# A change to a kernel

A Trainium2 kernel in raw Bass. Each change is traced through the code before it is run; then its result is given, and at the end why.

## The inputs

From the reference program:

~~~python
kernel_name = 'mk_seq_postln_d2_jaxref_r8_07a1cf'
~~~

The reference program's inputs, by name, type and shape:

~~~text
L0_attn_x: float32 [2, 1024, 128]
L0_attn_mask: bool [256, 256]
L0_attn_Wq: float32 [128, 128]
L0_attn_Wk: float32 [128, 128]
L0_attn_Wv: float32 [128, 128]
L0_attn_Wout: float32 [128, 128]
L0_ffn_wqkv: float32 [2, 128, 1536]
L0_ffn_q_scale: float32 [2, 64]
L0_ffn_k_scale: float32 [2, 64]
L0_ffn_wo: float32 [2, 512, 128]
L0_ffn_ln_g: float32 [2, 128]
L0_ffn_ln_b: float32 [2, 128]
L0_ffn_w1: float32 [2, 128, 682]
L0_ffn_b1: float32 [2, 682]
L0_ffn_w2: float32 [2, 341, 128]
L0_ffn_b2: float32 [2, 128]
L1_attn_Wq: float32 [2, 128, 128]
L1_attn_Wk: float32 [128, 128]
L1_attn_Wv: float32 [128, 128]
L1_attn_Wo: float32 [128, 256]
L1_ffn_gate_w: float32 [128, 8]
L1_ffn_fc_w: float32 [8, 128, 512]
L1_ffn_proj_w: float32 [8, 512, 128]
~~~

## The kernel

This version passes the check below. Parts that the changes do not touch are left out, as marked.

~~~python
import concourse.bass as bass
from concourse import mybir
from contextlib import ExitStack
F32 = mybir.dt.float32
F32R = mybir.dt.float32r
BF16 = mybir.dt.bfloat16
ALU = mybir.AluOpType
ACTF = mybir.ActivationFunctionType
AXX = mybir.AxisListType.X
P = 128
D = 128
NB = 2
SEQ = 1024
TPB = SEQ // P
NT = NB * TPB
BANK = 512
NEG = -3.3895313892515355e38
LOCAL_NEG = -1e30
EPS = 1e-5
H0, DH0 = 16, 8
GH = 4
NG = H0 // GH
STRIP = 32
QK_ROWS = 3 * DH0
AUG = QK_ROWS + 2
DEPTH = 2
H1, DH1 = 8, 64
INNER = H1 * DH1
WIN = 64
HID = int(D * 4 * 2 / 3)
HCH = -(-HID // 3)
HIDC = [min(HCH, HID - c * HCH) for c in range(3)]
BLK = WIN
SPAN = WIN + BLK
KEYS = WIN + P
QK_SCALE = 8.0
NKV, HS = 2, 128
NE, FF, TOPK = 8, 4 * D, 2
FCH = FF // P
CHUNK = 512
TPC = CHUNK // P
class Flow:
    def __init__(self, eng):
        self.eng, self.past, self.steps = eng, {}, 0
    def wait_ge(self, sem, value):
        if value > self.past.get(id(sem), 0):
            self.past[id(sem)] = value
            self.eng.wait_ge(sem, value)
    def up(self):
        self.steps += 1
        return 1
def program(nc, T):
    ctx = ExitStack()
    with ctx:
        def sb(name, shape, dt=F32):
            return ctx.enter_context(nc.sbuf_tensor(name, shape, dt))
        def sem(name):
            return ctx.enter_context(nc.semaphore(name))
        mm, tr = nc.tensor.matmul, nc.tensor.transpose
        vec, act, gps, sync = nc.vector, nc.scalar, nc.gpsimd, nc.sync
        psum = ctx.enter_context(nc.psum_tensor("psum", [P, 8, BANK], F32))
        bank = [psum[:, i, :] for i in range(8)]
# ... lines 63 to 72 left out
        stat = [sb(f"stat{i}", [P, 10]) for i in range(4)]
# ... lines 74 to 76 left out
        def lw(name, shape, dt=F32):
            return local_weights.enter_context(nc.sbuf_tensor(name, shape, dt))
# ... lines 79 to 87 left out
        def rb(name, shape, dt=F32):
            return region.enter_context(nc.sbuf_tensor(name, shape, dt))
        HALVES, QT = SEQ // BANK, BANK // P
# ... lines 91 to 103 left out
        PROBS = 12
# ... lines 105 to 110 left out
        UNITS = [(b, g, half) for b in range(NB) for g in range(NG) for half in range(HALVES)]
        PER = GH * QT
        SLOTS = len(UNITS) * PER
        LEAD, PVLAG, BEGIN = PER + 3, 3, -2
        END = SLOTS + LEAD + 22
        TURN = (0, 1, 2, 3)
        soon, later = {}, {}
        def at(table, slot, *use):
            table.setdefault(slot, []).append(use)
# ... lines 120 to 139 left out
        SOON = [use for slot in range(BEGIN, END) for use in soon.get(slot, ())]
        LATER = [use for slot in range(BEGIN, END) for use in later.get(slot, ())]
        sturn = {use: k for k, use in enumerate(SOON)}
        lturn = {use: k for k, use in enumerate(LATER)}
        A_OVER = len(LATER)
# ... lines 145 to 161 left out
        def rows_ready(eng, G, count):
            if G:
                eng.wait_ge(ld_q[G % 3], q_in[G])
            else:
                eng.wait_ge(a_qk, count)
        def tensor_a(pe):
            def open_soon(use):
                k = sturn[use]
                if k >= 3:
                    pe.wait_ge(a_act, k - 2)
                    if SOON[k - 3][0] == "qk":
                        pe.wait_ge(a_qk, SOON[k - 3][2] + 1)
                return bank[4 + k % 3]
            def open_later(use):
                k = lturn[use]
                if k >= 2:
                    pe.wait_ge(a_dve, k - 1)
                return bank[2 * (k % 2)], bank[2 * (k % 2) + 1]
            def values(c):
                u, kt = divmod(c, TPB)
                b, g, half = UNITS[u]
                pe.wait_ge(a_oT, u)
                pe.wait_ge(a_zero, 1)
                pe.wait_ge(p_ones, b + 1)
                pe.wait_ge(a_act, sturn["v", b, kt // 4] + 1)
                for hh in range(GH):
                    t = GH * c + hh
                    pe.wait_ge(a_act, sturn["s", t] + 1)
                    mm(bank[7][hh * STRIP:hh * STRIP + DH0 + 1, :], vaug[b][:, kt, g * GH + hh, :], probs[t % PROBS][:, :],
                       start=(kt == 0), stop=(kt == TPB - 1)).then_inc(a_pv, 1)
            def score(t):
                u, r = divmod(t, 2 * PER)
                b, g, half = UNITS[u]
                kt, hh = divmod(r, GH)
                out = open_soon(("s", t))
                pe.wait_ge(a_act, sturn["shift", u] + 1)
                mm(out, alone[u // 2 % 2][:, hh, kt * P:(kt + 1) * P], shifted[u % 2][:, :], start=True, stop=True).then_inc(a_soon, 1)
# ... lines 199 to 349 left out
        def vector_a(dv):
# ... lines 351 to 360 left out
            for slot in range(0, END + 5):
                for use in later.get(slot, ()):
# ... lines 363 to 365 left out
                    if use[0] == "max":
# ... lines 367 to 371 left out
                        if r == PER - 1:
# ... lines 373 to 375 left out
                            hi, lo = (nmax[u % 2][:, :, :, c] for c in (QK_ROWS, QK_ROWS + 1))
                            vec.tensor_scalar(hi, mx[u % 2][:, :, :], -1.0, None, ALU.mult).then_inc(v_own, dv.up())
                            dv.wait_ge(v_own, dv.steps)
                            vec.scalar_tensor_tensor(lo, mx[u % 2][:, :, :], -1.0, hi.bitcast(F32), ALU.mult,
                                                     ALU.subtract).then_inc(a_neg, 1)
                    elif use[0] == "z":
                        b, g, half = UNITS[use[1]]
# ... lines 383 to 389 left out
                        vec.tensor_tensor(zz, o[:, :, :, 0:DH0],
                                          rden[:, :, :].unsqueeze(3).to_broadcast([P, QT, GH, DH0]), ALU.mult).then_inc(a_dve, 1)
                    elif use[0] == "zo":
                        b, i = use[1:]
                        xs = x[:, b * TPB + 4 * i:b * TPB + 4 * i + 4, :].rearrange("p t d -> p (t d)")
                        vec.scalar_tensor_tensor(xs, xs, 2.0, out, ALU.mult, ALU.add).then_inc(a_dve, 1)
                for use in later.get(slot - 1, ()):
                    if use[0] == "zo" and use[1] == 0:
                        dv.wait_ge(a_dve, lturn[use] + 1)
                        for t in range(4 * use[2], 4 * use[2] + 4):
                            st = stat[t % 4]
                            vec.bn_stats(st[:, 0:6], x[:, t, :]).then_inc(v_own, dv.up())
                            dv.wait_ge(v_own, dv.steps)
                            vec.bn_aggr(st[:, 6:8], st[:, 0:6]).then_inc(v_own, dv.up())
                            dv.wait_ge(v_own, dv.steps)
                            vec.tensor_scalar(st[:, 9:10], st[:, 7:8], EPS, None, ALU.add).then_inc(a_eps, 1)
                for use in later.get(slot - 3, ()):
                    if use[0] == "zo" and use[1] == 0:
                        for t in range(4 * use[2], 4 * use[2] + 4):
                            dv.wait_ge(a_rstd, t + 1)
                            vec.tensor_scalar(x[:, t, :], x[:, t, :], stat[t % 4][:, 6:7], stat[t % 4][:, 8:9],
                                              ALU.subtract, ALU.mult).then_inc(a_ln, 1)
        def fold_tables(gp):
            half = DH1 // 2
            for l in range(DEPTH):
                gp.wait_ge(ld_rot[l], 16)
                gp.wait_ge(ld_layer[l], 16 * 17)
                for j in range(2):
                    c, s, g = 2 * j, 2 * j + 1, scales[l][:, j, :]
                    for tab, lo, src in ((c, 0, g[:, 0:half]), (c, half, g[:, half:]), (s, 0, g[:, half:]),
                                         (s, half, g[:, 0:half])):
                        gps.tensor_tensor(rot[l][:, tab, :, lo:lo + half], rot[l][:, tab, :, lo:lo + half],
                                          src.unsqueeze(1).to_broadcast([P, TPB, half]),
                                          ALU.mult).then_inc(p_fold, 1)
        def normals(gp):
            gp.wait_ge(p_half, 1)
            for i in range(TPB):
                gp.wait_ge(a_eps, i + 1)
                gps.tensor_tensor(stat[i % 4][:, 8:9], stat[i % 4][:, 9:10], minus_half[:, 0:1],
                                  ALU.pow).then_inc(a_rstd, 1)
        def gpsimd_a(gp):
            gps.memset(minus_half[:, :], -0.5).then_inc(p_half, 1)
            for i in range(2):
                gps.memset(alone[i][:, :, :].bitcast(F32), 0.0).then_inc(p_zero, 1)
            for b in range(NB):
                gps.memset(vaug[b][:, :, :, DH0:DH0 + 1], 1.0).then_inc(p_ones, 1)
            for i in range(1, 3):
                gps.memset(qrows[i][:, :].bitcast(F32), 0.0).then_inc(p_zero, 1)
            for b in range(NB):
                for i in range(4):
                    j, cols = 1 - i // 2, slice(i % 2 * BANK, (i % 2 + 1) * BANK)
                    gp.wait_ge(a_act, sturn["all", b, i] + 1)
                    gps.tensor_tensor(all_lo[:, j, cols], raw[i % 2][:, :], all_hi[:, j, cols].bitcast(F32),
                                      ALU.subtract).then_inc(p_lo, 1)
                if b:
                    normals(gp)
                else:
                    fold_tables(gp)
        def first_strips(sp):
            sp.wait_ge(p_zero, 2)
            rows_ready(sp, 0, 2)
            for hh in range(GH):
                rows = slice(hh * STRIP, (hh + 1) * STRIP)
                sync.dma_start(alone[0][rows, hh, :].bitcast(F32), krows[rows, :].bitcast(F32)).then_inc(ld_alone[0], 16)
            for hh in range(GH):
                rows = slice(hh * STRIP + QK_ROWS, (hh + 1) * STRIP)
                sync.dma_start(alone[1][rows, hh, :].bitcast(F32), krows[rows, :].bitcast(F32)).then_inc(ld_alone[1], 16)
# ... lines 457 to 480 left out
            def rows_of_x(b, i):
                t0 = b * TPB + 4 * i
                sync.dma_start(x[:, t0:t0 + 4, :],
                               T["x"][b, 4 * i * P:4 * (i + 1) * P].rearrange("(t p) d -> p t d", p=P)).then_inc(
                                   ld_x[2 * b + i], 16)
# ... lines 486 to 527 left out
        RS, RV, RR, RH = 4, 5, 3, 3
# ... lines 529 to 539 left out
        hS = [rb(f"f_h{i}", [P, D]) for i in range(RH)]
        zrow = rb("f_zero", [1, D // 2])
        nn = [rb(f"f_n{i}", [P, D]) for i in range(2)]
# ... lines 543 to 545 left out
        TILES = [(b, l, j) for b in range(NB) for l in range(DEPTH) for j in range(TPB)]
        N = len(TILES)
        ROUNDS = N + 7
        def tile(n):
            b, l, j = TILES[n]
            return b, l, j, b * TPB + j
        def last(n):
            return min(n, N)
        va_in, va_sum, h_in, h_sum = [], [0] * RV, [], [0] * RH
        for n in range(N):
            va_sum[n % RV] += 16 * (2 if TILES[n][2] else 1)
            va_in.append(va_sum[n % RV])
            h_sum[n % RH] += 16 * 2
            h_in.append(h_sum[n % RH])
        b_xT, b_h, b_q, b_k, b_v = sem("b_xT"), sem("b_h"), sem("b_q"), sem("b_k"), sem("b_v")
        b_sqq, b_sqk, b_rotq, b_rotk = sem("b_sqq"), sem("b_sqk"), sem("b_rotq"), sem("b_rotk")
# ... lines 562 to 569 left out
        ld_va = [sem(f"ld_va{i}") for i in range(RV)]
        ld_h = [sem(f"ld_h{i}") for i in range(RH)]
        ld_edge = [sem(f"ld_edge{i}") for i in range(RH)]
        f_eps, f_rstd = sem("f_eps"), sem("f_rstd")
        f_n, f_nTT, f_nT, f_g, f_a = sem("f_n"), sem("f_nTT"), sem("f_nT"), sem("f_g"), sem("f_a")
        f_gelu, f_u, f_w2, f_res = sem("f_gelu"), sem("f_u"), sem("f_w2"), sem("f_res")
        y_eps, y_rstd, y_out = sem("y_eps"), sem("y_rstd"), sem("y_out")
        def tensor_b(pe, after):
            XT, WO, NN, W2 = (slice(i * P, (i + 1) * P) for i in range(4))
            def turn_x(n):
                b, l, j, t = tile(n)
                if l:
                    pe.wait_ge(f_res, n - TPB + 1)
                else:
                    pe.wait_ge(a_ln, t + 1)
                pe.wait_ge(f_res, max(n - 5, 0))
                pe.wait_ge(b_res, max(n - 4, 0))
                tr(bank[7][:, XT], x[:, t, :], ident[:, :]).then_inc(b_xT, 1)
            def project_v(n):
                b, l, j, t = tile(n)
                pe.wait_ge(b_oTc, max(n - 3, 0))
                mm(bank[4], hTa[b][:, j * P:(j + 1) * P], wqkv[l][:, 2 * INNER:], start=True, stop=True).then_inc(b_v, 1)
            def project_q(n):
                b, l, j, t = tile(n)
                pe.wait_ge(b_h, n + 1)
                pe.wait_ge(ld_layer[l], 16 * 17)
                pe.wait_ge(b_qTc, max(n - 1, 0))
                pe.wait_ge(b_sqq, n)
                pe.wait_ge(b_rotq, n)
                mm(bank[2], hTa[b][:, j * P:(j + 1) * P], wqkv[l][:, 0:INNER], start=True, stop=True).then_inc(b_q, 1)
            def project_k(n):
                b, l, j, t = tile(n)
                pe.wait_ge(b_kTc, max(n - 1, 0))
                pe.wait_ge(b_sqk, n)
                pe.wait_ge(b_rotk, n)
                mm(bank[3], hTa[b][:, j * P:(j + 1) * P], wqkv[l][:, INNER:2 * INNER], start=True,
                   stop=True).then_inc(b_k, 1)
            def turn_q(n):
                pe.wait_ge(b_sum, 2 * n + 1)
                pe.wait_ge(b_sqq, last(n + 2))
                pe.wait_ge(b_rotq, last(n + 2))
                for c in range(INNER // P):
                    done = tr(bank[2][:, c * P:(c + 1) * P], rr[n % RR][:, 0, c * P:(c + 1) * P], ident[:, :])
                done.then_inc(b_qTT, 1)
            def turn_k(n):
                pe.wait_ge(b_kn, n + 1)
                pe.wait_ge(b_sqk, last(n + 2))
                pe.wait_ge(b_rotk, last(n + 2))
                for c in range(INNER // P):
                    done = tr(bank[3][:, c * P:(c + 1) * P], rr[n % RR][:, 1, c * P:(c + 1) * P], ident[:, :])
                done.then_inc(b_kTT, 1)
            def masks(n):
                pe.wait_ge(b_exp, n)
                for hp in range(2):
                    mm(bank[hp], identb[:, :], local_mask[:, 0 if TILES[n][2] else 1, :, :].rearrange("p a k -> p (a k)"),
                       start=True, stop=False)
            def scores(n):
                b, l, j, t = tile(n)
                qb, kb = qT[n % 2], kT[n // TPB % 2]
                pe.wait_ge(b_qTc, n + 1)
                pe.wait_ge(b_kTc, n + 1)
                for p in range(H1 // 2):
                    for hp in range(2):
                        rows = slice(hp * DH1, (hp + 1) * DH1)
                        for m in range(P // BLK):
                            k0 = j * P + m * BLK
                            done = mm(bank[hp][m * BLK:(m + 1) * BLK, p * SPAN:(p + 1) * SPAN],
                                      qb[rows, p, m * BLK:(m + 1) * BLK], kb[rows, p, k0:k0 + SPAN],
                                      start=False, stop=(p == H1 // 2 - 1))
                done.then_inc(b_s, 1)
            def turn_p(n, hp):
                pe.wait_ge(b_div[hp], n + 1)
                pe.wait_ge((f_gelu, f_u)[hp], max(n - 1, 0))
                for p in range(H1 // 2):
                    done = tr(bank[5 + hp][:, p * P:(p + 1) * P], pp[hp][n % 2][:, p, :], ident[:, :])
                done.then_inc(b_pT[hp], 1)
            def values(n):
                pe.wait_ge(ld_va[n % RV], va_in[n])
                pe.wait_ge(b_vc, last(n + 4))
                for hp in range(2):
                    pe.wait_ge(b_pTd[hp], n + 1)
                for p in range(H1 // 2):
                    for m, v in enumerate((va[n % RV], vv[n % RV])):
                        for hp in range(2):
                            q0 = p * P + m * BLK
                            done = mm(bank[4][hp * DH1:(hp + 1) * DH1, q0:q0 + BLK], v[:, 2 * p + hp, :],
                                      pT[hp][n % 2][:, p, m * BLK:(m + 1) * BLK], start=True, stop=True)
                done.then_inc(b_o, 1)
            def out_proj(n):
                b, l, j, t = tile(n)
                pe.wait_ge(b_oTc, n + 1)
                pe.wait_ge(f_nT, n)
                for c in range(INNER // P):
                    done = mm(bank[7][:, WO], ooT[n % 2][:, c, :], wo[l][:, c, :], start=(c == 0),
                              stop=(c == INNER // P - 1))
                done.then_inc(b_wo, 1)
            def turn_n(n):
                pe.wait_ge(f_n, n + 1)
                pe.wait_ge(b_h, last(n + 6))
                tr(bank[7][:, NN], nn[n % 2][:, :], ident[:, :]).then_inc(f_nTT, 1)
            def up_proj(n, half):
                b, l, j, t = tile(n)
                pe.wait_ge(f_nT, n + 1)
                pe.wait_ge(b_pTd[half], last(n + 2))
                for c in range(3):
                    lo, w = (HID, 0)[half] + c * HCH, HIDC[c]
                    done = mm(bank[5 + half][0:w, c * P:(c + 1) * P], w1[l][:, lo:lo + w], nT[n % 2][:, :],
                              start=True, stop=True)
                done.then_inc((f_g, f_a)[half], 1)
            def down_proj(n):
                b, l, j, t = tile(n)
                pe.wait_ge(f_u, n + 1)
                pe.wait_ge(b_res, last(n + 2))
                for c in range(3):
                    w = HCH if c == 2 else HIDC[c]
                    done = mm(bank[7][:, W2], uT[n % 2][0:w, c, :], w2[l][0:w, c, :], start=(c == 0), stop=(c == 2))
                done.then_inc(f_w2, 1)
            pe.wait_ge(a_dve, A_OVER)
            turn_x(0)
            for r in range(ROUNDS):
                if 0 <= r - 2 < N:
                    turn_q(r - 2)
                if 0 <= r - 4 < N:
                    values(r - 4)
                if 0 <= r - 5 < N:
                    turn_n(r - 5)
                if 0 <= r - 2 < N:
                    masks(r - 2)
                    turn_k(r - 2)
                if 0 <= r - 4 < N:
                    out_proj(r - 4)
                if 0 <= r - 5 < N:
                    up_proj(r - 5, 0)
                if 0 <= r - 2 < N:
                    scores(r - 2)
                if 0 <= r - 5 < N:
                    up_proj(r - 5, 1)
                after(r, 0)
                if r < N:
                    project_q(r)
                if 0 <= r - 3 < N:
                    turn_p(r - 3, 0)
                if r < N:
                    project_k(r)
                    project_v(r)
# ... lines 715 to 722 left out
        def scalar_b(ac, after):
            half = D // 2
            ac.wait_ge(a_dve, A_OVER)
            def gelu(n):
                b, l, j, t = tile(n)
                ac.wait_ge(f_g, n + 1)
                for c in range(3):
                    w = HIDC[c]
                    done = act.activation(gl[n % 2][0:w, c, :], bank[5][0:w, c * P:(c + 1) * P], ACTF.Gelu,
                                          bias=b1[l][0:w, 3 + c:4 + c], scale=1.0)
                done.then_inc(f_gelu, 1)
            def square(n, part):
                ac.wait_ge((b_q, b_k)[part], n + 1)
                ac.wait_ge((b_ssq, b_clip)[part], n)
                act.square(sq[part][:, :], bank[2 + part]).then_inc((b_sqq, b_sqk)[part], 1)
            def attend(n, hp):
                for p in range(H1 // 2):
                    h = 4 * hp + p
                    done = act.activation(pp[hp][n % 2][:, p, :], bank[hp][:, p * SPAN:(p + 1) * SPAN], ACTF.Exp,
                                          bias=mxl[n % 2][:, h:h + 1], scale=ss[n % RS][:, 2 * p + hp:2 * p + hp + 1],
                                          accum_out=rdl[n % 2][:, h:h + 1])
                return done
            def turned_x(n):
                b, l, j, t = tile(n)
                ac.wait_ge(b_xT, n + 1)
                ac.wait_ge(b_zero, 1)
                act.copy(hTa[b][0:half, j * P:(j + 1) * P], bank[7][0:half, 0:P])
                act.copy(hTa[b][half:P, j * P + 1:(j + 1) * P + 1], bank[7][half:P, 0:P]).then_inc(b_h, 1)
            for r in range(ROUNDS):
# ... lines 752 to 772 left out
                if 0 <= n < N:
                    ac.wait_ge(b_max, n + 1)
                    ac.wait_ge(b_pT[1], max(n - 1, 0))
                    attend(n, 0)
                if r < N:
                    square(r, 0)
                    square(r, 1)
                    ac.wait_ge(b_v, r + 1)
                    ac.wait_ge(b_o, max(r - RV + 1, 0))
                    act.copy(vv[r % RV][:, :, :].rearrange("p h d -> p (h d)"), bank[4]).then_inc(b_vc, 1)
                after(r, 1)
                after(r, 2)
        def vector_b(dv, after):
            half = DH1 // 2
            def rotate(n, part):
# ... lines 788 to 791 left out
                def table(k, lo, w):
                    return rot[l][:, 2 * part + k, j, lo:lo + w].unsqueeze(1).to_broadcast([P, H1, w])
# ... lines 794 to 797 left out
                vec.tensor_tensor(a1, v, table(0, 0, DH1), ALU.mult)
                vec.tensor_tensor(a2[:, :, 0:half], v[:, :, half:], table(1, 0, half), ALU.mult)
                vec.tensor_tensor(a2[:, :, half:], v[:, :, 0:half], table(1, half, half),
                                  ALU.mult).then_inc((b_rotq, b_rotk)[part], 1)
            def squares(n, part):
                dv.wait_ge((b_sqq, b_sqk)[part], n + 1)
                dv.wait_ge(b_exp, max(n - RS + 1, 0))
                total = vec.reduce_sum(ss[n % RS][:, part * H1:(part + 1) * H1],
                                       sq[part][:, :].rearrange("p (h d) -> p h d", h=H1), AXX)
                if part:
                    total.then_inc(v_own, dv.up())
                else:
                    total.then_inc(b_ssq, 1)
            def clip(n):
                s = ss[n % RS][:, :]
                dv.wait_ge(v_own, dv.steps)
                vec.tensor_scalar(s, s, 1e-24, None, ALU.max).then_inc(b_clip, 1)
            def spread(src, st, done):
                vec.bn_stats(st[:, 0:6], src).then_inc(v_own, dv.up())
                dv.wait_ge(v_own, dv.steps)
                vec.bn_aggr(st[:, 6:8], st[:, 0:6]).then_inc(v_own, dv.up())
                dv.wait_ge(v_own, dv.steps)
                vec.tensor_scalar(st[:, 9:10], st[:, 7:8], EPS, None, ALU.add).then_inc(done, 1)
            def normal(dst, src, st):
                return vec.tensor_scalar(dst, src, st[:, 6:7], st[:, 8:9], ALU.subtract, ALU.mult)
            dv.wait_ge(a_dve, A_OVER)
            for i, v in enumerate(va):
                vec.memset(v[0:WIN, :, :], 0.0).then_inc(b_vzero, 1)
            def gated(n):
                b, l, j, t = tile(n)
                dv.wait_ge(f_a, n + 1)
                dv.wait_ge(f_gelu, n + 1)
                dv.wait_ge(b_zero, 2)
                for c in range(3):
                    w = HIDC[c]
                    done = vec.scalar_tensor_tensor(uT[n % 2][0:w, c, :], bank[6][0:w, c * P:(c + 1) * P],
                                                    b1[l][0:w, c:c + 1], gl[n % 2][0:w, c, :], ALU.add, ALU.mult)
                done.then_inc(f_u, 1)
            def turned(n, hp):
                dv.wait_ge(b_pT[hp], n + 1)
                vec.tensor_copy(pT[hp][n % 2][:, :, :].rearrange("p a q -> p (a q)"), bank[5 + hp]).then_inc(b_pTd[hp], 1)
            def maxima(n):
                dv.wait_ge(b_s, n + 1)
                dv.wait_ge(b_exp, max(n - 1, 0))
                mx8 = mxl[n % 2][:, :].rearrange("p (a k) -> p a k", a=2)
                for hp in range(2):
                    vec.reduce_max(mx8[:, hp, :], bank[hp].rearrange("p (a k) -> p a k", k=SPAN),
                                   AXX).then_inc(v_own, dv.up())
                dv.wait_ge(v_own, dv.steps)
                dv.wait_ge(b_rn, n + 1)
                rq = ss[n % RS][:, 0:H1].rearrange("p (k a) -> p a k", a=2)
                vec.scalar_tensor_tensor(mx8, mx8, -1.0, rq, ALU.mult, ALU.mult).then_inc(b_max, 1)
            def residual(n):
                b, l, j, t = tile(n)
                dv.wait_ge(b_wo, n + 1)
                dv.wait_ge(b_keep, b * TPB + (TPB if l else j + 1))
                vec.tensor_tensor(x[:, t, :], bank[7][:, P:2 * P], x[:, t, :], ALU.add).then_inc(b_res, 1)
            def second_residual(n):
                t = tile(n)[3]
                dv.wait_ge(f_w2, n + 1)
                if n < N - 1:
                    dv.wait_ge(ld_edge[n % RH], 16 * (n // RH + 1))
                vec.tensor_tensor(x[:, t, :], bank[7][:, 3 * P:], x[:, t, :], ALU.add).then_inc(f_res, 1)
            def row_statistics(n):
                dv.wait_ge(ld_h[n % RH], h_in[n])
                if n:
                    dv.wait_ge(ld_edge[(n - 1) % RH], 16 * ((n - 1) // RH + 1))
                else:
                    dv.wait_ge(b_zero, 1)
                spread(hS[n % RH][:, :], stat[n % 4], f_eps)
            for r in range(ROUNDS):
                if 0 <= r - 1 < N:
                    rotate(r - 1, 1)
                n = r - 5
                if 0 <= n < N:
                    l = TILES[n][1]
                    dv.wait_ge(f_nTT, n + 1)
                    vec.tensor_scalar(nT[n % 2][:, :], bank[7][:, 2 * P:3 * P], ln[l][:, 0:1], ln[l][:, 1:2], ALU.mult,
                                      ALU.add).then_inc(f_nT, 1)
                if 0 <= r - 1 < N:
                    squares(r - 1, 0)
                n = r - 3
                if 0 <= n < N:
                    dv.wait_ge(b_exp, n + 1)
                    vec.reciprocal(rdl[n % 2][:, :], rdl[n % 2][:, :]).then_inc(b_rden, 1)
                if 0 <= r - 4 < N:
                    residual(r - 4)
                if 0 <= r - 1 < N:
                    squares(r - 1, 1)
                n = r - 6
                if 0 <= n < N and TILES[n][1]:
                    t = tile(n)[3]
                    dv.wait_ge(f_res, n + 1)
                    vec.tensor_tensor(x[:, t, :], x[:, t, :], xin[:, t, :], ALU.add).then_inc(v_own, dv.up())
                    dv.wait_ge(v_own, dv.steps)
                    spread(x[:, t, :], statb[t % 4], y_eps)
                if 0 <= r - 1 < N:
                    clip(r - 1)
                after(r, 0)
                if 0 <= r - 2 < N:
                    maxima(r - 2)
                if 0 <= r - 5 < N:
                    gated(r - 5)
                if 0 <= r - 3 < N:
                    turned(r - 3, 0)
                after(r, 1)
                n = r - 7
                if 0 <= n < N and TILES[n][1]:
                    t = tile(n)[3]
                    dv.wait_ge(y_rstd, t + 1)
                    normal(x[:, t, :], x[:, t, :], statb[t % 4]).then_inc(y_out, 1)
                if 0 <= r - 4 < N:
                    row_statistics(r - 4)
                if r < N:
                    rotate(r, 0)
                if 0 <= r - 5 < N:
                    second_residual(r - 5)
                if 0 <= r - 3 < N:
                    turned(r - 3, 1)
                n = r - 4
                if 0 <= n < N:
                    dv.wait_ge(f_rstd, n + 1)
                    normal(nn[n % 2][:, :], hS[n % RH][:, :], stat[n % 4]).then_inc(f_n, 1)
                if r < TPB:
                    spread(x[:, TPB + r, :], statb[r % 4], a_eps)
                if 0 < r <= TPB:
                    dv.wait_ge(a_rstd, TPB + r)
                    normal(x[:, TPB + r - 1, :], x[:, TPB + r - 1, :], statb[(r - 1) % 4]).then_inc(a_ln, 1)
                after(r, 2)
        def gpsimd_b(gp, after):
            gp.wait_ge(a_dve, A_OVER)
            for b in range(NB):
                gps.memset(hTa[b][:, 0:1], 0.0)
            gps.memset(zrow[:, :], 0.0)
            gps.memset(hS[0][0:1, D // 2:], 0.0)
            for i in range(2):
                done = gps.memset(kT[i][:, :, 0:WIN], 0.0)
            done.then_inc(b_zero, 1)
            for u in uT:
                done = gps.memset(u[:, :, :], 1.0)
            done.then_inc(b_zero, 1)
            def power(st, ready, count, done):
                gp.wait_ge(ready, count)
                gps.tensor_tensor(st[:, 8:9], st[:, 9:10], minus_half[:, 0:1], ALU.pow).then_inc(done, 1)
            def divide(n, hp):
                gp.wait_ge(b_rden, n + 1)
                gps.tensor_tensor(pp[hp][n % 2][:, :, :], pp[hp][n % 2][:, :, :],
                                  rdl[n % 2][:, 4 * hp:4 * hp + 4].unsqueeze(2).to_broadcast([P, H1 // 2, P]),
                                  ALU.mult).then_inc(b_div[hp], 1)
            def rows(n, part):
                gp.wait_ge((b_rotq, b_rotk)[part], n + 1)
                gp.wait_ge((b_qTT, b_kTT)[part], max(n - RR + 1, 0))
                gps.tensor_tensor(rr[n % RR][:, part, :], t1[part][:, :], t2[part][:, :], ALU.add).then_inc(b_sum, 1)
            for r in range(ROUNDS):
                if r < N:
                    b, l, j, t = tile(r)
                    if not l:
                        gp.wait_ge(a_ln, t + 1)
                        gps.tensor_copy(xin[:, t, :], x[:, t, :]).then_inc(b_keep, 1)
                if r < N:
                    rows(r, 0)
                if 0 <= r - 2 < N:
                    divide(r - 2, 0)
                n = r - 6
                if 0 <= n < N and TILES[n][1]:
                    t = tile(n)[3]
                    power(statb[t % 4], y_eps, t + 1, y_rstd)
                if 0 <= r - 2 < N:
                    divide(r - 2, 1)
                after(r + 1, 0)
                if r < N:
                    rows(r, 1)
                n = r
                if n < N:
                    gp.wait_ge(b_clip, n + 1)
                    gps.tensor_tensor(ss[n % RS][:, :], ss[n % RS][:, :], minus_half[:, :], ALU.pow).then_inc(b_rn, 1)
                after(r + 1, 1)
                n = r - 3
                if 0 <= n < N:
                    power(stat[n % 4], f_eps, n + 1, f_rstd)
                n = r
                if n < N:
                    gp.wait_ge(b_rn, n + 1)
                    gp.wait_ge(b_sum, 2 * n + 2)
                    kv = rr[n % RR][:, 1, :].rearrange("p (h d) -> p h d", h=H1)
                    gps.tensor_tensor(kv, kv, ss[n % RS][:, H1:].unsqueeze(2).to_broadcast([P, H1, DH1]),
                                      ALU.mult).then_inc(b_kn, 1)
                if r < TPB:
                    power(statb[r % 4], a_eps, TPB + r + 1, a_rstd)
                after(r + 1, 2)
        def sync_b(sp, after):
            half = D // 2
            sp.wait_ge(a_dve, A_OVER)
            for j in range(NKV):
                sync.dma_start(w0[:, j, :], T["Wq1T"][j]).then_inc(ld_c, 16)
            sync.dma_start(w0[:, 2, :], T["Wk1T"]).then_inc(ld_c, 16)
            sync.dma_start(w0[:, 3, :], T["Wv1T"]).then_inc(ld_c, 16)
            sp.wait_ge(b_zero, 1)
            sp.wait_ge(b_vzero, RV)
            for r in range(ROUNDS):
                n = r - 4
                if 0 <= n < N:
                    b, l, j, t = tile(n)
                    i, i1 = n % RH, (n + 1) % RH
                    sp.wait_ge(b_res, n + 1)
                    sp.wait_ge(f_n, max(n - RH + 2, 0))
                    sync.dma_start(hS[i][:, 0:half], x[:, t, 0:half]).then_inc(ld_h[i], 16)
                    sync.dma_start(hS[i][1:P, half:], x[0:P - 1, t, half:]).then_inc(ld_h[i], 16)
                    if n < N - 1:
                        sync.dma_start(hS[i1][0:1, half:], x[P - 1:P, t, half:] if j < TPB - 1 else zrow[:, :]).then_inc(
                            ld_edge[n % RH], 16)
                n = r
                if n < N:
                    j = TILES[n][2]
                    i, i1 = n % RV, (n + 1) % RV
                    sp.wait_ge(b_vc, n + 1)
                    sp.wait_ge(b_o, max(n - RV + 2, 0))
                    sync.dma_start(va[i][P - BLK:, :, :], vv[i][0:BLK, :, :]).then_inc(ld_va[i], 16)
                    if j < TPB - 1:
                        sync.dma_start(va[i1][0:WIN, :, :], vv[i][P - WIN:, :, :]).then_inc(ld_va[i1], 16)
                after(r, 2)
        region.close()
        local_weights.close()
        region = ExitStack()
        def skip(name, size):
            rb(f"c_skip_{name}", [P, size // 4])
# ... lines 1024 to 1045 left out
        FCB = 3
# ... lines 1047 to 1053 left out
        NU = NT * NKV
        CHUNKS = NT // TPC
        PAIRS = [(n, e) for n in range(CHUNKS) for e in range(NE)]
        NQ = len(PAIRS)
        MIX = 2 * TPC + 8
        FIRST, STEPS = -6, MIX + NQ + 1
        AFTER = {}
        for i in range(FIRST, STEPS + 1):
            AFTER.setdefault(min(divmod(i - FIRST + 3 * (N + 2), 3), (ROUNDS - 1, 2)), []).append(i)
        def spans(i):
            nk = i // NKV % TPB + 1
            return [(lo, min(lo + QT, nk)) for lo in range(0, nk, QT)]
# ... lines 1066 to 1068 left out
        TILES_D = []
# ... lines 1070 to 1075 left out
        for k, use in enumerate(TILES_D):
# ... lines 1077 to 1080 left out
        def turn_bank(i):
            return bank[2 if i < 0 else 0]
        def qkv_bank(t):
            return bank[3 if t < 7 else 6 if 2 * (t - 3) + 1 < MIX - 1 else 1]
# ... lines 1085 to 1099 left out
        def tensor_c(pe):
            def vacant(use):
                if prior[use] is None:
                    if room[use] < 6:
                        pe.wait_ge(c_pT, halves[NU])
                    else:
                        pe.wait_ge(c_rot, MIX // 2 + 2)
                    return
                q, f = prior[use]
                if f < FCH:
                    pe.wait_ge(d_gelu, FCH * q + f + 1)
                else:
                    pe.wait_ge(d_acc, q + 1)
            def up(q, f):
                n, e = PAIRS[q]
                vacant((q, f))
                pe.wait_ge(d_fclo, e + 1)
                pe.wait_ge(d_xlo, (n + 1) * TPC)
                cols, fs = bank[room[q, f]][:, :], slice(f * P, (f + 1) * P)
                hi, lo = (s[:, n * TPC:(n + 1) * TPC, :].rearrange("p a t -> p (a t)") for s in (x_hi, x_lo))
                mm(cols, fc_lo[:, e, fs], hi, start=True, stop=False)
                mm(cols, fc_hi[:, e, fs], lo, start=False, stop=False)
                mm(cols, fc_hi[:, e, fs], hi, start=False, stop=True).then_inc(d_fc, 1)
            def down(q):
                n, e = PAIRS[q]
                vacant((q, FCH))
                pe.wait_ge(ld_pj, 16 * NE)
                pe.wait_ge(d_gelu, FCH * (q + 1))
                for a in range(TPC):
                    for f in range(FCH):
                        done = mm(bank[room[q, FCH]][:, a * P:(a + 1) * P], hid[q % 2][:, f, a * P:(a + 1) * P],
                                  pj[:, e, f, :], start=(f == 0), stop=(f == FCH - 1))
                done.then_inc(d_pj, 1)
# ... lines 1133 to 1152 left out
            def turn_p(u):
                for n, (lo, hi) in enumerate(spans(u)):
                    pe.wait_ge(c_exp, halves[u] + n + 1)
                    for k in range(lo, hi):
                        done = tr(bank[2 + 2 * (u % 2) + n][:, (k - lo) * P:(k - lo + 1) * P],
                                  pc[u % 2][:, k * P:(k + 1) * P], ident[:, :])
                    done.then_inc(c_pTT, 1)
            def values(u):
# ... lines 1161 to 1163 left out
                pe.wait_ge(c_on, u)
                pe.wait_ge(c_oT, max(t - 1 if h == 0 else t, 0))
                pe.wait_ge(c_res, max(t - 1, 0))
                if 2 * t + 1 >= MIX - 1:
                    pe.wait_ge(c_rot, min(t + 4, NT))
# ... lines 1169 to 1172 left out
            def ups(q, fs):
                if 0 <= q < NQ:
                    for f in fs:
                        up(q, f)
            def project_o(t):
                if 0 <= t < NT:
                    pe.wait_ge(c_on, min(2 * t + 4, NU))
                    pe.wait_ge(c_oT, t + 1)
                    pe.wait_ge(ld_wo1, 16 * NKV)
                    for h in range(NKV):
                        done = mm(bank[1][:, 3 * P:4 * P], ocT[t % 2][:, h, :], wo1[:, h, :], start=(h == 0),
                                  stop=(h == NKV - 1))
                    done.then_inc(c_wo, 1)
# ... lines 1186 to 1199 left out
            def gate_logits(t):
                if 0 <= t < NT:
                    pe.wait_ge(d_xT, t + 1)
                    pe.wait_ge(ld_g, 16)
                    mm(bank[0][:, 0:NE], xTd[:, t, :], gate_w[:, :], start=True, stop=True).then_inc(d_lg_mm, 1)
            def step(i):
# ... lines 1206 to 1226 left out
                else:
                    t = s + 3
                    if t < NT:
                        pe.wait_ge(y_out, t + 1)
                        pe.wait_ge(*((b_qTc, N) if i < 0 else (b_exp, N)))
                        pe.wait_ge(c_qkT, max(t - 2, 0))
                        if t >= 8:
                            pe.wait_ge(d_lg, t - 7)
# ... lines 1235 to 1268 left out
            def after(r, k):
                for i in AFTER.get((r, k), ()):
                    if i < STEPS:
                        step(i)
            return after
        def scalar_c(ac):
            def gelus(q, fs):
                if 0 <= q < NQ:
                    for f in fs:
                        ac.wait_ge(d_fc, FCH * q + f + 1)
                        act.activation(hid[q % 2][:, f, :], bank[room[q, f]], ACTF.Gelu).then_inc(d_gelu, 1)
            def attend(i):
                ac.wait_ge(c_max, i + 1)
                ac.wait_ge(b_sum, 2 * N)
                for n, (lo, hi) in enumerate(spans(i)):
                    act.activation(pc[i % 2][:, lo * P:hi * P], bank[2 + 2 * (i % 2) + n][:, 0:(hi - lo) * P],
                                   ACTF.Exp, bias=mc[i % 4][:, 2:3], scale=float(HS) ** -0.5).then_inc(c_exp, 1)
# ... lines 1286 to 1336 left out
            def after(r, k):
                for i in AFTER.get((r, k), ()):
                    if i < STEPS:
                        step(i)
            return after
        def vector_c(dv):
            def own(done):
                done.then_inc(v_own, dv.up())
                dv.wait_ge(v_own, dv.steps)
            def spread(src, st, done):
                own(vec.bn_stats(st[:, 0:6], src))
                own(vec.bn_aggr(st[:, 6:8], st[:, 0:6]))
                vec.tensor_scalar(st[:, 9:10], st[:, 7:8], EPS, None, ALU.add).then_inc(done, 1)
            def normal(t, st):
                return vec.tensor_scalar(x[:, t, :], x[:, t, :], st[:, 6:7], st[:, 8:9], ALU.subtract, ALU.mult)
            def gates_below_max(n):
                gt, g = gate[:, n * TPC:(n + 1) * TPC, :], g1[:, n * TPC:(n + 1) * TPC, :]
                dv.wait_ge(d_lg, TPC * (n + 1))
                own(vec.reduce_max(g[:, :, 0], gt, AXX))
                vec.tensor_tensor(gt, gt, g.to_broadcast([P, TPC, NE]), ALU.subtract).then_inc(d_sub, 1)
            def gating(n):
                ts = slice(n * TPC, (n + 1) * TPC)
# ... lines 1359 to 1375 left out
                own(vec.reciprocal(g, g))
                vec.tensor_tensor(w, w, g.to_broadcast(wide), ALU.mult).then_inc(d_gate, 1)
            def experts(q):
                if not 0 <= q < NQ:
# ... lines 1380 to 1394 left out
            def residual(t):
                if 0 <= t < NT:
                    dv.wait_ge(c_wo, t + 1)
                    vec.tensor_tensor(x[:, t, :], bank[1][:, 3 * P:4 * P], x[:, t, :], ALU.add).then_inc(c_res, 1)
                    dv.wait_ge(c_res, t + 1)
                    spread(x[:, t, :], stat[t % 4], c_eps)
# ... lines 1401 to 1413 left out
            def step(i):
                s, odd = divmod(i, 2)
                if 0 <= i < NU:
# ... lines 1417 to 1420 left out
                    if len(spans(i)) == 2:
                        own(vec.tensor_tensor(mb[:, 0:1], mb[:, 0:1], mb[:, 1:2], ALU.max))
                    vec.tensor_scalar(mb[:, 2:3], mb[:, 0:1], -float(HS) ** -0.5, None, ALU.mult).then_inc(c_max, 1)
                u = i - 1
                if 0 <= u < NU:
# ... lines 1426 to 1430 left out
                if 0 <= u < NU:
# ... lines 1432 to 1434 left out
                    own(vec.reciprocal(mb[:, 3:4], bank[1][:, HS:HS + 1]))
                    vec.tensor_scalar(oc[t % 2][:, h, :], bank[1][:, 0:HS], mb[:, 3:4], None, ALU.mult).then_inc(c_on, 1)
                if odd:
                    experts(i - MIX - 1)
# ... lines 1439 to 1445 left out
                if not odd and 0 <= t < NT:
                    dv.wait_ge(c_rstd, t + 1)
                    normal(t, stat[t % 4]).then_inc(c_ln, 1)
                t = s - 4
                if 0 <= t < NT:
                    if not odd:
                        dv.wait_ge(d_xhi, t + 1)
                        vec.tensor_tensor(x_lo[:, t, :], xTd[:, t, :], x_hi[:, t, :].bitcast(F32),
                                          ALU.subtract).then_inc(d_xlo, 1)
                    else:
                        dv.wait_ge(d_lg_mm, t + 1)
# ... lines 1457 to 1464 left out
                if 0 <= q < NQ and PAIRS[q][1] == NE - 1:
                    for t in range(PAIRS[q][0] * TPC, (PAIRS[q][0] + 1) * TPC):
                        dv.wait_ge(z_rstd, t + 1)
                        normal(t, statb[t % 4]).then_inc(z_out, 1)
                if not odd:
                    experts(i - MIX - 1)
            def after(r, k):
                for i in AFTER.get((r, k), ()):
                    step(i)
            return after
        def gpsimd_c(gp):
            def power(st, ready, count, done):
                gp.wait_ge(ready, count)
                gps.tensor_tensor(st[:, 8:9], st[:, 9:10], minus_half[:, 0:1], ALU.pow).then_inc(done, 1)
            def step(i):
                s, odd = divmod(i, 2)
                if i == FIRST:
                    gp.wait_ge(b_rotk, N)
                    gp.wait_ge(b_kTT, N)
                    for b in range(NB):
                        gps.memset(vc[b][:, :, HS:HS + 1], 1.0).then_inc(c_one, 1)
                t = s + 3
                if odd and t < NT:
                    gp.wait_ge(c_rot, t + 1)
                    gps.tensor_tensor(r1[t % 2][:, :, :], r1[t % 2][:, :, :], r2[t % 2][:, :, :],
                                      ALU.add).then_inc(c_rsum, 1)
# ... lines 1491 to 1494 left out
                if odd and 0 <= e < NE:
                    gp.wait_ge(d_fchi, e + 1)
                    gps.tensor_tensor(fc_lo[:, e, :], fc_in[e % FCB][:, :], fc_hi[:, e, :].bitcast(F32),
                                      ALU.subtract).then_inc(d_fclo, 1)
                q = i - MIX - 1
                if 0 <= q < NQ and PAIRS[q][1] == NE - 1:
                    for t in range(PAIRS[q][0] * TPC, (PAIRS[q][0] + 1) * TPC):
                        power(statb[t % 4], z_eps, t + 1, z_rstd)
            def after(r, k):
                for i in AFTER.get((r, k), ()):
                    if i < STEPS:
                        step(i)
            return after
        def sync_c(sp):
            def expert(e):
                if e >= FCB:
                    sp.wait_ge(d_fclo, e - FCB + 1)
                sync.dma_start(fc_in[e % FCB][:, :], T["fc_w"][e]).then_inc(ld_fc[e % FCB], 16)
            def after(r, k):
                if r == N - TPB + 2:
                    sp.wait_ge(b_rotk, TPB * (2 * NB - 1))
                    sync.dma_start(rot[0][:, :, :, :].rearrange("p a t d -> p (a t d)"),
                                   T["c_rope"].rearrange("p a t d -> p (a t d)")).then_inc(ld_rope, 16)
                elif r == N + 1:
                    sp.wait_ge(b_k, N)
                    for j in range(NKV):
                        sync.dma_start(wo1[:, j, :], T["Wo1T"][j * P:(j + 1) * P, :]).then_inc(ld_wo1, 16)
                    sync.dma_start(gate_w[:, :], T["gate_w"]).then_inc(ld_g, 16)
                elif r == ROUNDS - 1:
                    sp.wait_ge(b_s, N)
                    for e in range(FCB):
                        expert(e)
                    sp.wait_ge(b_wo, N)
                    for e in range(NE):
                        sync.dma_start(pj[:, e, :, :], T["proj_w"][e].rearrange("(f p) d -> p f d", p=P)).then_inc(ld_pj, 16)
                    for e in range(FCB, NE):
                        expert(e)
                    for n in range(CHUNKS):
                        b, m = divmod(n, TPB // TPC)
                        sp.wait_ge(z_out, TPC * (n + 1))
                        sync.dma_start(T["out"][b, m * CHUNK:(m + 1) * CHUNK].rearrange("(t p) d -> p t d", p=P),
                                       x[:, n * TPC:(n + 1) * TPC, :]).then_inc(store, 16)
                    sp.wait_ge(store, 16 * CHUNKS)
# ... lines 1538 to 1541 left out
        def _(eng):
            sp = Flow(eng)
            sync_a(sp)
            sync_b(sp, sync_c(sp))
        @block.tensor
        def _(eng):
            pe = Flow(eng)
            tensor_a(pe)
            tensor_b(pe, tensor_c(pe))
        @block.vector
        def _(eng):
            dv = Flow(eng)
            vector_a(dv)
            vector_b(dv, vector_c(dv))
        @block.scalar
        def _(eng):
            ac = Flow(eng)
            scalar_a(ac)
            scalar_b(ac, scalar_c(ac))
        @block.gpsimd
        def _(eng):
            gp = Flow(eng)
            gpsimd_a(gp)
            gpsimd_b(gp, gpsimd_c(gp))
_NAMES = {"x": "L0_attn_x", "Wq": "L0_attn_Wq", "Wk": "L0_attn_Wk", "Wv": "L0_attn_Wv", "Wout": "L0_attn_Wout",
# ... lines 1567 to 1576 left out
    both = np.stack([np.where(seen, 0.0, LOCAL_NEG), np.where(seen & (k >= 0), 0.0, LOCAL_NEG)], 1)
# ... lines 1578 to 1593 left out
    power = ((t - SEQ // 2) / f(WIN // 2)).astype(f)
# ... lines 1595 to 1607 left out
def lay_out(inputs):
    import numpy as np
    a = {name: np.ascontiguousarray(inputs[full]) for name, full in _NAMES.items()}
    a["Wq1T"] = np.ascontiguousarray(np.transpose(inputs["L1_attn_Wq"], (0, 2, 1)))
    for name in ("q", "k"):
        heads = a[f"W{name}"][:, :GH * DH0].reshape(D, GH, 1, DH0).repeat(3, 2).reshape(D, GH, QK_ROWS)
        strips = np.zeros((D, GH, STRIP), heads.dtype)
        strips[:, :, :QK_ROWS] = heads
        a[f"c_w{name}"] = strips.reshape(D, P)
    for name, full in (("Wk1T", "L1_attn_Wk"), ("Wv1T", "L1_attn_Wv"), ("Wo1T", "L1_attn_Wo")):
        a[name] = np.ascontiguousarray(np.transpose(inputs[full]))
    return {**a, **constants()}
def kernel(**inputs):
    import numpy as np
    import concourse.bacc as bacc
    from concourse.bass_utils import run_bass_kernel_spmd as launch
    inputs = {k: np.asarray(v) for k, v in inputs.items()}
    arrays = {f"in_{k}": v for k, v in lay_out(inputs).items()}
    nc = bacc.Bacc("TRN2", target_bir_lowering=False, num_devices=1)
    T = {k[3:]: nc.dram_tensor(k, v.shape, mybir.dt.from_np(v.dtype), kind="ExternalInput").ap()
         for k, v in arrays.items()}
    T["out"] = nc.dram_tensor("out", (NB, SEQ, D), F32, kind="ExternalOutput").ap()
    program(nc, T)
    return launch(nc, [arrays], core_ids=[0]).results[0]["out"]
~~~

## The check

Each version is built for the chip and then run in the instruction-level simulator with its race detector on. The run must end, and the outputs must be finite and agree with the reference within bounds. A version can fail by a data race, a semaphore race, a deadlock, NaN or inf, wrong values, a read of memory that it has not written, or a refusal by the build. The simulator fills memory that was never written with NaN and refuses most reads of bytes that still belong to an earlier tile. The race detector takes semaphore waits and drains, with what follows from them, as order. Queue order serves between TensorE's matmuls and transposes, except in the row-tile case below; on another engine it does not order a compute instruction's write after an earlier compute instruction's read, whatever the distance. It also counts as data races, when nothing orders them, two engines on one PSUM bank and 32-partition quadrant, reads included; two matmuls from different row tiles of one tiling mode into one bank and quadrant; and two Pool instructions in which different Q7 cores both read or both write the same 16 partitions, the cores being counted from each operand's start partition. A wait on an engine's compute instruction covers its earlier compute instructions. Most reads of SBUF or PSUM bytes last written under another tensor's name are refused, padding included.

## Change 1, to the kernel above

~~~diff
--- before.py
+++ after.py
@@ -914,10 +914,6 @@
                     second_residual(r - 5)
                 if 0 <= r - 3 < N:
                     turned(r - 3, 1)
-                n = r - 4
-                if 0 <= n < N:
-                    dv.wait_ge(f_rstd, n + 1)
-                    normal(nn[n % 2][:, :], hS[n % RH][:, :], stat[n % 4]).then_inc(f_n, 1)
                 if r < TPB:
                     spread(x[:, TPB + r, :], statb[r % 4], a_eps)
                 if 0 < r <= TPB:
@@ -974,7 +970,12 @@
                 after(r + 1, 1)
                 n = r - 3
                 if 0 <= n < N:
-                    power(stat[n % 4], f_eps, n + 1, f_rstd)
+                    st = stat[n % 4]
+                    power(st, f_eps, n + 1, f_rstd)
+                    gp.wait_ge(f_rstd, n + 1)
+                    gp.wait_ge(f_nTT, max(n - 1, 0))
+                    gps.tensor_scalar(nn[n % 2][:, :], hS[n % RH][:, :], st[:, 6:7], st[:, 8:9], ALU.subtract,
+                                      ALU.mult).then_inc(f_n, 1)
                 n = r
                 if n < N:
                     gp.wait_ge(b_rn, n + 1)
~~~

### Trace

1. Hunks, in order.
 - `vector_b`: removes `dv.wait_ge(f_rstd, n + 1)` and the `normal` that writes `nn[n % 2]` from `hS[n % RH]` and `stat[n % 4]`, with its `f_n` increment.
 - `gpsimd_b`: after `power(st, f_eps, n + 1, f_rstd)` at n = r-3, adds waits on `f_rstd` and `f_nTT`, then `gps.tensor_scalar` into `nn[n % 2]`, incrementing `f_n`.

2. Operands. `nn`, `hS` and `stat` are F32 SBUF tensors of 128 partitions; the two scalars are [P,1] F32 columns 6 and 8. No PSUM is touched, so the Pool restriction is met. The arithmetic, (h - mean) * rstd, is unchanged. The Trainium skill does not list tensor_scalar on GPSIMD explicitly; nothing printed forbids it.

3. Are the inputs complete? `row_statistics(n)` waits for `ld_h` and the previous `ld_edge` (or `b_zero` at n = 0). `spread` then waits for bn_stats and bn_aggr through `v_own` before its `f_eps` increment. Pool waits `f_eps >= n + 1`, so it inherits the landed DMAs and column 6. At n=0 the zeroed edge of `hS[0]` precedes the increment of `b_zero`. At n=17, `hS[2]` and `stat[1]` follow the same chain.

4. Column 8 is written by Pool's `power`, then read by Pool. The Trainium skill's GPSIMD page warns that consecutive Pool instructions are no barrier between Q7 cores. Here `gp.wait_ge(f_rstd, n + 1)` stands between them. `f_rstd` has one producer and now one waiter.

5. May `nn[n % 2]` be overwritten too early? At n=0,1 the wait value is 0 and there is no earlier use in this phase. At n=2, `f_nTT >= 1` means turn_n(0) has read `nn[0]`. At n=17, `>= 16` covers turn_n(15); at n=31, `>= 30` covers turn_n(29), both reading `nn[1]`. The count is exact.

6. Lost order on `stat[n % 4]`: vector's `spread` for n rewrites what Pool's normal(n-4) reads. In vector round n+4, `dv.wait_ge(f_nTT, n)` is met earlier for tile n-1. turn_n(n-1) waited `f_n >= n`, so Pool's normal(n-1), and everything before it, is complete. For n=4, round 8, `f_nTT >= 4` covers normal(0).

7. Lost order on `hS`: sync at tile n writes `hS[n % 3]`, and the edge of `hS[(n+1) % 3]`, last used by tile n-2. `sp.wait_ge(f_n, max(n - RH + 2, 0))` asks n-1, which covers normal(n-2). At n=2 it asks 1; at n=30 it asks 29. Vector's bn_stats read precedes `f_eps`, hence `f_n`.

8. Could the new wait close a cycle? In Pool round r, n=r-3. The existing `f_eps` wait needs residual(n), hence out_proj(n) in tensor round r+1. That lies after turn_n(n-1), which needs `f_n >= n`, given by Pool round r-1. So `f_nTT >= n-1` is already true when `f_eps` passes. First trips: Pool round 3 makes `f_n` 1 and turn_n(0) runs in tensor round 5. Last: Pool round 34 makes `f_n` 32 for tensor round 36.

9. Does a later Pool increment gate that `f_eps`? Vector round r+1 needs `b_rn >= r` for maxima(r-1) and `b_div[0] >= r-1` for turned(r-2,0); both precede the new code. turn_k(r-1) needs `b_kn >= r`, from Pool round r-1. `a_rstd` for the next tile is waited after row_statistics. No cycle appears.

10. Flow and duplicates: `f_n` now increments only on Pool, 32 times, and is read by tensor and sync. Its totals stay the same.

11. Phase C reuses the region and `stat`. In vector round 36, `f_nTT >= 32` proves every Pool read of `hS` and `stat` finished; its use of `stat` in residual(0) follows attention values whose step falls at i >= 1, round 36 slot 1 or later. Steps as early as round 35 might write over old `hS` bytes relying on vector's former order. The placement lines and rotation code are left out, so nothing is concluded there.

12. Numerics and neighbours: `after(r + 1, 1)` precedes the new code, and the `kv` product that follows touches `rr` and `ss`, not `nn`. All new Pool operands start at partition 0, so each core keeps to the same partitions.

13. Weighing: the riskiest new access is Pool's write of `nn[n % 2]` against TensorE's read, closed by `gp.wait_ge(f_nTT, max(n - 1, 0))`. The `stat` reuse is closed by vector's own `f_nTT` wait. The residual doubt is the hidden phase C layout. The forecast is a pass.

Verdict before the run: it passes the check (chance of passing: 83 in 100).

### Result

The version failed with a data race.

~~~text
PsumBankConflict: PSUM bank conflict (core 0): PE WRITE(psum) and the earlier DVE READ(psum) both use PSUM bank 7, partitions 0-31, and nothing orders them: the earlier instruction is DVE instruction #1238 and engine PE is only synchronized with DVE instructions through #1237.
Prior Instruction I-10382 : DVE TensorTensor wait:S[f_w2]>=31 out=[dt.float32@x_set+1792:[[2048, 128], [1, 128]]] in=[dt.float32@psum_set+3968:[[4096, 128], [1, 128]], dt.float32@x_set+1792:[[2048, 128], [1, 128]]] op=AluOpType.add  update:S[f_res]++1
Current Instruction I-6179 :  PE Matmult wait:S[f_n]>=32 out=[dt.float32@psum_set+3840:[[4096, 128], [1, 128]]] in=[dt.float32@ident_set:[[128, 128], [1, 128]], dt.float32@f_n1_set:[[128, 128], [1, 128]]] start_tensor_calc=True stop_tensor_calc=True is_transpose=True tile_size=(128, 128) tile_position=(0, 0)  update:S[f_nTT]++1
~~~

## Trying a fix

The DVE read is `second_residual(30)`: it waits `f_w2` >= 31 and reads bank 7 from column 384 (3968 - 3584). The PE write is `turn_n(31)`: it waits `f_n` >= 32 and writes column 256 of that bank. In vector round 35 the order is `row_statistics(31)`, `second_residual(30)` and, before the change, `normal` for tile 31. Removing that `normal` made `f_n` follow Pool's chain, which inherits from the vector queue only up to the `f_eps` increment, one instruction before the residual. Up to n = 30, `values(n + 1)` stands earlier in the tensor round and waits for `turned(n + 1, 1)`, which follows `second_residual(n - 1)`. Tile 31 has no `values(32)`. The repair must give `turn_n(n)` the order after `second_residual(n - 1)`: `f_res` >= n. There it also serves the later bank 7 writes.

~~~diff
--- before.py
+++ after.py
@@ -666,4 +666,5 @@
             def turn_n(n):
                 pe.wait_ge(f_n, n + 1)
+                pe.wait_ge(f_res, n)
                 pe.wait_ge(b_h, last(n + 6))
                 tr(bank[7][:, NN], nn[n % 2][:, :], ident[:, :]).then_inc(f_nTT, 1)
~~~

At n = 31 the wait asks `f_res` >= 31, the increment of `second_residual(30)`, so bank 7 is free. No cycle should arise: the original `f_n` already implied this, and that residual needs only `down_proj(30)`, likely issued in an earlier tensor round. At n = 0 the value is 0. Sync still gets residual order through `b_res`. The remaining risk is order that left-out phase C lines drew from vector's removed `f_rstd` wait or from `f_n`. Chance of passing: 84 in 100.

The patched version passed the check.

The run confirms that `pe.wait_ge(f_res, n)` closes the bank 7 conflict and that no further fault shows in the check; the patched version was not run on a chip. The patch cures the fault and keeps the whole change. Up to n = 30 the wait repeats an order already there, and at n = 31 it restores the former one, so it gives up no overlap that the unchanged kernel had. The forecast's `down_proj(30)`, "likely issued in an earlier tensor round", guessed at left-out lines. Its "needs only" also leaves out the residual's wait on `ld_edge`; `row_statistics(31)`, earlier in the same queue, already waits for that same count.

## Why change 1 failed

The deciding rule is in the check: two engines on one PSUM bank and 32-partition quadrant need an order between them, even where their columns are disjoint. Before the change, the increment of `f_n` stood after the residual's read in VectorE's queue and so covered it. The Trainium skill's PSUM page says that such an overlap raises `PSUM_COLLISION` and can corrupt reads, so a chip is exposed too (not run).

The trace in hindsight. No step visited the bank 7 reads of `second_residual`. Steps 5, 6 and 7 covered `nn`, `stat` and `hS`. Step 10 called the totals of `f_n` unchanged without asking which VectorE instructions each increment used to cover. The printed order in `vector_b` put `second_residual(r - 5)` ahead of the removed block, with only `turned(r - 3, 1)` between them, and `turn_n` and `second_residual` both name `bank[7]`. Tracing the last tile through `turn_n` would have exposed the gap.

Step 13 accordingly ranked the write to `nn` as riskiest, and that write was in fact ordered.

Step 11 also miscounts: with FIRST = -6, step -6 falls at divmod(102, 3) = (34, 0), so phase C steps begin in round 34, not 35 (on Pool, which calls `after(r + 1, 0)`, in its loop round 33). That is not the reported fault, and the patched version passed.

To carry over. When a semaphore's increment moves to another engine, list the earlier instructions on the old engine that it covered, PSUM bank reads included. For each one that conflicts with an access a consumer makes after its wait, find what still orders the two, and add a wait only where nothing does. Check the last trips separately, where neighbouring tiles' waits drop out or are capped.
